# A change to a kernel

A Trainium2 kernel in raw Bass. Each change is traced through the code before it is run; then its result is given, and at the end why.

## The inputs

From the reference program:

~~~python
kernel_name = 'mk_xattn_seq_d2_seqx_r8_9d7c83'
~~~

The reference program's inputs, by name, type and shape:

~~~text
x: float32 [32, 64, 128]
ctx_768: float32 [32, 64, 96]
L0_xattn_Wq1: float32 [128, 1024]
L0_xattn_Wk1: float32 [128, 1024]
L0_xattn_Wv1: float32 [128, 1024]
L0_xattn_Wo1: float32 [1024, 128]
L0_xattn_bo1: float32 [128]
L0_xattn_Wq2: float32 [128, 1024]
L0_xattn_Wk2: float32 [96, 1024]
L0_xattn_Wv2: float32 [96, 1024]
L0_xattn_Wo2: float32 [1024, 128]
L0_xattn_bo2: float32 [128]
L0_xattn_Wp: float32 [128, 1024]
L0_xattn_bp: float32 [1024]
L0_xattn_Wf: float32 [512, 128]
L0_xattn_bf: float32 [128]
L0_xattn_g1: float32 [128]
L0_xattn_b1: float32 [128]
L0_xattn_g2: float32 [128]
L0_xattn_b2: float32 [128]
L0_xattn_g3: float32 [128]
L0_xattn_b3: float32 [128]
L1_xattn_Wq: float32 [128, 128]
L1_xattn_bq: float32 [128]
L1_xattn_Wk: float32 [96, 128]
L1_xattn_bk: float32 [128]
L1_xattn_Wv: float32 [96, 128]
L1_xattn_bv: float32 [128]
L1_xattn_Wo: float32 [128, 128]
L1_xattn_bo: float32 [128]
L1_xattn_ln_g: float32 [128]
L1_xattn_ln_b: float32 [128]
L1_xattn_W1: float32 [128, 512]
L1_xattn_b1: float32 [512]
L1_xattn_W2: float32 [512, 128]
L1_xattn_b2: float32 [128]
~~~

## The kernel

This version passes the check below. Parts that the changes do not touch are left out, as marked.

~~~python
import concourse.bass as bass
from concourse import mybir
from contextlib import ExitStack
F32 = mybir.dt.float32
F32R = mybir.dt.float32r
ACT = mybir.ActivationFunctionType
ALU = mybir.AluOpType
AX = mybir.AxisListType
B, N, D, C = 32, 64, 128, 96
H, DH = 16, 64
H1 = D // H
FF = 4 * D
EPS = 1e-5
ROWS = 128
TILES = B * N // ROWS
T = 2
GB = T * ROWS // N
GR = T * ROWS
GROUPS = TILES // T
PAIRS = H // 2
BANK = 512
SELF, CROSS, GEGLU, CROSS2, FFN = range(5)
# ... lines 23 to 36 stand in the diff
class Step:
    def __init__(self, phase, first, turn=None, turns=1):
        self.phase, self.first, self.turn, self.turns = phase, first, turn, turns
        self.parity = first % 2
    def ahead(self, k):
        if self.first + k < GROUPS:
            return Step(self.phase, self.first + k, self.turn, self.turns)
        assert self.turn is None
        return Step(self.phase + 1, self.first + k - GROUPS) if self.phase + 1 < PHASES else None
    def before(self):
        if self.first > 0:
            return Step(self.phase, self.first - 1, self.turn, self.turns)
        return Step(SELF, GROUPS - 1) if self.phase == CROSS else None
    def is_group(self, phase, first):
        return self.turn is None and self.phase == phase and self.first == first
    def at(self, scale, offset=0):
        if self.turn is None:
            return self.first * scale + offset
        return self.turn * (2 * scale) + (self.first * scale + offset)
class Counts:
    def __init__(self):
        self.total, self.value, self.uses, self.start = {}, {}, [], {}
# ... lines 59 to 64 stand in the diff
    def tick(self, name, key, n=1):
        self.total[name] = self.total.get(name, 0) + n
# ... lines 67 to 75 stand in the diff
                self.tick(name, (p, g))
            if (p in (SELF, CROSS) and (p, g) != (SELF, 0)) or (p == GEGLU and g < 2):
# ... lines 78 to 88 left out
    def p(self, p, g, which=None):
# ... lines 90 to 93 left out
        kind = "proj" if p in (SELF, CROSS) else "up"
# ... lines 95 to 101 left out
    def group(self, p, g):
        self.start[("act", p, g)] = self.total["act"]
        self.start[("dve", p, g)] = self.total["dve"]
# ... lines 105 to 138 stand in the diff
                for i in (2, 3):
                    self.use("pt", p, g - 1, i)
# ... lines 141 to 173 left out
    def softmax(self, p, g, t):
        for name in ("max", "shifted", "exp"):
            self.tick(name, (p, g, t))
        if p != CROSS2:
            for name in ("scores", "sums", "recip", "probs"):
                self.tick(name, (p, g, t))
# ... lines 180 to 192 left out
    def at(self, name, step, *rest, kind=None):
        head = (name,) if kind is None else (name, kind)
        tail = rest if kind is None else (rest or (0,))
        return self.linear(lambda g: self.value[(*head, step.phase, g, *tail)], step)
    def start_of(self, name, step):
        return self.linear(lambda g: self.start[(name, step.phase, g)], step)
    def bank(self, kind, step, i=0):
        return self.uses.index((kind, step.phase, step.first, i)) % 3
def attention_blocks(nc, w, out):
    cnt = Counts()
    ctx = ExitStack()
    with ctx:
        def sb(name, shape, dt=F32):
            return ctx.enter_context(nc.sbuf_tensor(name, shape, dt))
        def ps(name, shape):
            return ctx.enter_context(nc.psum_tensor(name, shape, F32))
        def sem(name):
            return ctx.enter_context(nc.semaphore(name))
        rows = sb("rows", [ROWS, TILES * D])
        rows2 = sb("rows2", [ROWS, TILES * D])
        ident = sb("ident", [128, 128])
        headmask = sb("headmask", [128, H])
        eightmask = sb("eightmask", [128, H // 2])
        fourmask = sb("fourmask", [128, H // 4])
# ... lines 217 to 223 stand in the diff
        w1_s = [sb(f"w1_{n}", [D, FF], F32R) for n in "hr"]
        wf = sb("wf", [128, FF // 128, D])
# ... lines 226 to 240 left out
        cT = [sb(f"cT{n}", [C, GR]) for n in range(2)]
        src = [[sb(f"src{n}{m}", [D, GR], F32R) for m in "hr"] for n in range(2)]
# ... lines 243 to 249 stand in the diff
        sm = sb("sm", [ROWS, T, H])
        rc = sb("rc", [ROWS, T, H])
# ... lines 252 to 254 left out
        raw = {SELF: {"q": pr[0][:, :], "k": pr[1][:, :], "v": pt[0][:, :, :].rearrange("p a n -> p (a n)")},
               CROSS: {"q": rows2[:, 0:H * DH], "k": rows2[0:C, H * DH:2 * H * DH],
                       "v": hid[0][0:C, :, :].rearrange("p a n -> p (a n)")}}
        qT, kT = ([sb(f"{m}T{n}", [D, GR]) for n in range(2)] for m in "qk")
# ... lines 259 to 264 stand in the diff
        BIAS = 100
        FIRST_VECTORS = {G1: "L0_xattn_g1", B1_: "L0_xattn_b1"}
# ... lines 267 to 270 left out
        scp = ps("scp", [128, 4, BANK])
        stage = [ps(f"stage{n}", [128, BANK]) for n in range(3)]
        out0p = ps("out0p", [128, BANK])
        full = sem("stage_full")
        act = sem("stage_copied_act")
        dve = sem("stage_copied_dve")
# ... lines 277 to 281 left out
        recip = sem("recip")
        probs = sem("probs")
# ... lines 284 to 286 left out
        out0 = sem("out0")
# ... lines 288 to 298 left out
        gelued = sem("gelued")
        masked = sem("masked")
# ... lines 301 to 306 stand in the diff
        high_self = sem("high_self")
        rest_self = sem("rest_self")
        high_v = sem("high_v")
        high_cross = sem("high_cross")
        rest_cross = sem("rest_cross")
        loaded_w = [{k: sem(f"loaded_w{k}{p}") for k in "kqvo"} for p in (SELF, CROSS)]
# ... lines 313 to 345 left out
        def home(kind, step, i=0):
# ... lines 347 to 356 left out
        def far(s):
            starts = s.turn is None and s.first == GROUPS - 1 and s.phase in (CROSS, CROSS2)
            three = s.ahead(3) if starts or s.phase in (GEGLU, FFN) else None
# ... lines 360 to 364 left out
        def halves(ap):
            return ap.rearrange("p (h n) -> p h n", n=N)
# ... lines 367 to 371 left out
        def value_copy(s, u, b):
            t, i = divmod(u, 2)
# ... lines 374 to 380 stand in the diff
                with nc.allow_non_contiguous_dma(reason="vectors of at most 1024 values"):
                    eng.dma_start(cols[:, dst:dst + v.shape[1]], v).then_inc(signal, 16)
            else:
                eng.dma_start(bias[:, dst - BIAS, :], w[name][None, :].to_broadcast([128, D])).then_inc(signal, 16)
        block = ctx.enter_context(nc.Block())
        @block.sync
        def _(sp):
            x = w["x"].rearrange("b n d -> (b n) d").rearrange("(t p) d -> p t d", p=ROWS)
            def load_rows(first, n, signal):
                sp.dma_start(rows[:, first * D:(first + n) * D].rearrange("p (t d) -> p t d", d=D),
# ... lines 391 to 397 stand in the diff
            load_rows(0, T, loaded_rows[0])
# ... lines 399 to 447 left out
        def _(pe):
            def stage_for(group, kind, step, i=0):
# ... lines 450 to 457 left out
                if group is not None and (group.phase in (GEGLU, FFN) or group.is_group(CROSS2, 0)):
                    into = n - cnt.start[("uses", group.phase, group.first)]
                    if into == 2 and cnt.uses[n - 3][0] != "down":
                        pe.wait_ge(dve, cnt.start_of("dve", group))
                    if into < 3:
                        return bank
                elif group is None and n < 3:
# ... lines 465 to 471 stand in the diff
                    pe.wait_ge(dve, cnt.at("dve", Step(p, g, turn, turns), i, kind=kind))
                return bank
            def keep_warm(bank, n):
                for _ in range(n):
                    nc.tensor.matmul(bank[:, 0:128], ident[:, :], ident[:, :], start=True, stop=True)
            def three(dst, weights, moving, start=True):
# ... lines 478 to 481 left out
            def x_step(s, group):
# ... lines 483 to 493 left out
            def proj_step(s, group, which=range(8)):
# ... lines 495 to 509 left out
            def p_step(s, group, which=range(4)):
# ... lines 511 to 535 left out
            def v_step(s, group):
# ... lines 537 to 539 left out
                for b in range(GB):
                    for e in range(2):
                        last = nc.tensor.matmul(bank[64 * e:64 * e + 64, b * N:(b + 1) * N],
                                                cT[s.parity][:, b * N:(b + 1) * N],
# ... lines 544 to 552 stand in the diff
                        for b in range(2):
                            n = slice((2 * t + b) * N, (2 * t + b + 1) * N)
# ... lines 555 to 557 left out
            def cross2_scores_step(s, before):
# ... lines 559 to 564 left out
                for t in range(T):
                    for b in range(2):
                        for r in range(4):
                            q = slice(32 * r, 32 * r + 32)
                            last = nc.tensor.matmul(scp[64 * b:64 * b + 64, r, t * 4 * N:(t + 1) * 4 * N],
# ... lines 570 to 576 stand in the diff
                if s.is_group(CROSS, 0):
# ... lines 578 to 592 stand in the diff
                        a = 4 * c + q
                        last = nc.tensor.transpose(scp[:, 2 * t + c, q * 128:(q + 1) * 128],
                                                   pr[t][:, a * 128:(a + 1) * 128], ident[:, :])
                    last.then_inc(turned, 1)
            def cross2_turn_step(s, t):
                for c in range(2):
# ... lines 599 to 603 left out
                    for q in range(4):
                        a = 4 * c + q
                        last = nc.tensor.transpose(bank[:, q * 128:(q + 1) * 128],
# ... lines 607 to 613 stand in the diff
                pe.wait_ge(pt_dve, cnt.at("pt_dve", s, t))
                for m in range(PAIRS // 2):
                    for b in range(2):
                        for e in range(2):
                            for i in range(2):
                                h = slice(64 * i, 64 * i + 64)
                                last = nc.tensor.matmul(
                                    banks[i][64 * e:64 * e + 64, m * ROWS + b * N:m * ROWS + (b + 1) * N],
                                    vt[h, 2 * t + b, (2 * m + e) * DH:(2 * m + e + 1) * DH],
# ... lines 623 to 643 stand in the diff
                    if s.is_group(CROSS2, 0):
                        pe.wait_ge(dve, cnt.at("dve", Step(GEGLU, GROUPS - 1), kind="down"))
# ... lines 646 to 661 left out
            def wo_step(s, group):
# ... lines 663 to 667 left out
                last.then_inc(full, 1)
            def group(s):
# ... lines 670 to 710 stand in the diff
                        cross2_turn_step(before, 1)
# ... lines 712 to 755 left out
            keep_warm(out0p, WARM_UP)
            x_step(Step(SELF, 0), None)
# ... lines 758 to 770 stand in the diff
                    last = copy(xT[s.parity][:, :], bank[:, 0:GR])
                else:
                    g = {SELF: G1, CROSS: G2, GEGLU: G3, FFN: G4}[s.phase]
                    if s.is_group(CROSS, 0):
                        sc.wait_ge(loaded_small, 16 * len(VECTORS))
                    last = nc.scalar.activation(xT[s.parity][:, :], bank[:, 0:GR], ACT.Identity,
                                                scale=cols[:, g:g + 1], bias=cols[:, g + 1:g + 2])
# ... lines 778 to 785 stand in the diff
                    last = copy(ctx_src[s.parity][0][:, :], cT[s.parity][:, :])
                last.then_inc(high, 1)
            def p_step(s, which=range(4)):
# ... lines 789 to 795 stand in the diff
                elif s.phase == CROSS2:
                    sc.wait_ge(full, cnt.at("full", s, kind="qk"))
# ... lines 798 to 813 left out
            def exp_step(s, t):
                sc.wait_ge(shifted, cnt.at("shifted", s, t))
                nc.scalar.activation(pr[t][:, :], pr[t][:, :], ACT.Exp, scale=scale[s.phase]).then_inc(exped, 1)
            def load_table(function):
                nc.scalar.activation(seen_act[:, :], ident[:, 0:1], function)
            def pt_step(s, t):
                sc.wait_ge(turned, cnt.at("turned", s, t, 0))
                copy(pt[t][:, 0:4, :], scp[:, 2 * t, :].rearrange("p (q n) -> p q n", q=4)).then_inc(pt_act, 1)
            def cross2_pt_step(s, t):
                for c in range(2):
                    sc.wait_ge(full, cnt.at("full", s, 2 * t + c, kind="pt"))
                    copy(pt[t][:, 4 * c:4 * c + 4, :],
                         home("pt", s, 2 * t + c)[:, :].rearrange("p (q n) -> p q n", q=4)).then_inc(act, 1)
# ... lines 827 to 836 stand in the diff
                w = H * DH // n
                for c in which or range(n):
                    copy(to[:, c * w:(c + 1) * w], raw[p][key][:, c * w:(c + 1) * w]).then_inc(signal, 1)
            def at_step(s):
                sc.wait_ge(full, cnt.at("full", s, kind="at"))
                copy(attT[:, :], home("at", s)[:, 0:GR]).then_inc(act, 1)
# ... lines 843 to 890 stand in the diff
                        cross2_pt_step(before, 1)
# ... lines 892 to 924 left out
            sc.wait_ge(loaded_first, 16 * len(FIRST_VECTORS))
            x_step(Step(SELF, 0))
            high_step(SELF, "q", high_self, 2, (1,))
# ... lines 928 to 933 stand in the diff
            def rest_step(key, c, n):
                of = {"q": wq_s, "k": wk_s, "v": wv_s}[key][SELF]
                at = slice(c * (H * DH // n), (c + 1) * (H * DH // n))
                nc.vector.tensor_tensor(of[1][:, at], raw[SELF][key][:, at], of[0].bitcast(F32)[:, at],
                                        ALU.subtract).then_inc(rest_self, 1)
            def stats_step(s):
# ... lines 940 to 951 left out
            def norm_step(s, turned=None):
# ... lines 953 to 964 left out
            def p_step(s, which=range(4)):
# ... lines 966 to 972 stand in the diff
                elif s.phase == CROSS2 and which[0] == 0:
                    ve.wait_ge(full, cnt.at("full", s, kind="v"))
# ... lines 975 to 988 left out
            def max_step(s, t):
                ve.wait_ge(scores, cnt.at("scores", s, t))
                sc3 = scp[:, 2 * t:2 * t + 2, :].rearrange("p c (h n) -> p (c h) n", n=N)
                nc.vector.tensor_reduce(mx[:, t, :], sc3, AX.X, ALU.max).then_inc(maxed, 1)
            def shift_step(s, t):
                sc3 = scp[:, 2 * t:2 * t + 2, :].rearrange("p c (h n) -> p (c h) n", n=N)
                ve.wait_ge(maxed, cnt.at("max", s, t))
                nc.vector.tensor_tensor(halves(pr[t][:, :]), sc3, mx[:, t, :, None].to_broadcast([ROWS, H, N]),
                                        ALU.subtract).then_inc(shifted, 1)
            def cross2_max_step(s, t):
                ve.wait_ge(scores, cnt.at("scores", s))
                nc.vector.tensor_reduce(mx[:, t, :].rearrange("p (r h) -> p r h", h=4), quarters(t), AX.X, ALU.max)\
                    .then_inc(maxed, 1)
# ... lines 1002 to 1008 left out
            def cross2_norm_step(s):
                ve.wait_ge(out0, cnt.at("out0", s))
                o = out0p[:, 0:T * H * (H1 + 1)].rearrange("p (x v) -> p x v", v=H1 + 1)
                r = rc[:, :, :].rearrange("p t h -> p (t h)")[:, :, None]
                nc.vector.reciprocal(r, o[:, :, H1:H1 + 1]).then_inc(normr, 1)
                ve.wait_ge(normr, cnt.at("norm", s))
                nc.vector.tensor_tensor(att[:, :, :].rearrange("p t (h v) -> p (t h) v", v=H1), o[:, :, 0:H1],
                                        r.to_broadcast([ROWS, T * H, H1]), ALU.mult).then_inc(atted, 1)
            def sum_step(s, t):
                ve.wait_ge(exped, cnt.at("exp", s, t))
                nc.vector.tensor_reduce(sm[:, t, :], halves(pr[t][:, :]), AX.X, ALU.add).then_inc(summed, 1)
                ve.wait_ge(summed, cnt.at("sums", s, t))
# ... lines 1021 to 1031 stand in the diff
                                      scp[:, 2 * t + 1, :].rearrange("p (q n) -> p q n", q=4)).then_inc(pt_dve, 1)
# ... lines 1033 to 1039 stand in the diff
                nc.vector.tensor_tensor(row_slice(rows2, s, 0, T).rearrange("p (t d) -> p t d", t=T),
                                        bank[:, 0:GR].rearrange("p (t d) -> p t d", t=T),
                                        bias[:, None, BO3, :].to_broadcast([ROWS, T, D]), ALU.add).then_inc(dve, 1)
            def group(s):
# ... lines 1044 to 1104 stand in the diff
                    if before:
                        wo_step(before)
# ... lines 1107 to 1139 left out
            for c in range(2):
                ve.wait_ge(high_self, 3 + c)
                rest_step("k", c, 2)
            ve.wait_ge(loaded_w[SELF]["v"], 16)
            nc.vector.tensor_copy(wv_s[SELF][0][:, :], raw[SELF]["v"]).then_inc(high_v, 1)
# ... lines 1145 to 1150 stand in the diff
            nc.gpsimd.memset(ident[:, :], 0.0).then_inc(made_ident, 1)
            gp.wait_ge(made_ident, 1)
# ... lines 1153 to 1155 left out
            def rstd_step(s):
                gp.wait_ge(epsed, cnt.at("rstd", s))
                nc.gpsimd.tensor_tensor(rstd[s.parity][:, :], veps[s.parity][:, :], neghalf[:, :], ALU.pow)\
                    .then_inc(rooted, 1)
            def bias_step(s):
# ... lines 1161 to 1186 left out
            def norm_step(s, turned):
                if turned:
                    gp.wait_ge(full, cnt.at("full", turned, kind="x"))
                gp.wait_ge(rooted, cnt.at("rstd", s))
                nc.gpsimd.tensor_tensor(xn[:, :, :], row_slice(rows, s, 0, T).rearrange("p (t d) -> p t d", t=T),
                                        mv[s.parity][:, :, 0:1].to_broadcast([ROWS, T, D]), ALU.subtract)                    .then_inc(centred, 1)
                gp.wait_ge(centred, cnt.at("centred", s))
                nc.gpsimd.tensor_tensor(xn[:, :, :], xn[:, :, :], rstd[s.parity][:, :, None].to_broadcast([ROWS, T, D]),
                                        ALU.mult).then_inc(normed, 1)
            def weight_step(key, n):
                high_part, rest_part = {"q": wq_s, "k": wk_s, "v": wv_s}[key][CROSS]
# ... lines 1198 to 1203 stand in the diff
                nc.gpsimd.tensor_tensor(rest_part[:, :], whole[:, :], high_part.bitcast(F32)[:, :],
                                        ALU.subtract).then_inc(rest_w, 1)
            def mask_step(s):
                gp.wait_ge(act, cnt.at("act", s, kind="qk"))
# ... lines 1208 to 1217 left out
            def group(s):
                one, two = s.ahead(1), s.ahead(2)
                three = far(s)
# ... lines 1221 to 1237 stand in the diff
                    if s.is_group(CROSS, 1):
# ... lines 1239 to 1246 stand in the diff
                    if one and one.phase == CROSS2:
                        mask_step(one)
# ... lines 1249 to 1274 left out
            gp.wait_ge(made_vb, 2)
            for n in range(2):
                for e in range(2):
                    one = (e + 1) * (H1 + 1) - 1
# ... lines 1279 to 1284 stand in the diff
    import numpy as _np
    import concourse.bacc as _bacc
# ... lines 1287 to 1299 left out
~~~

## The check

Each version is built for the chip and then run in the instruction-level simulator with its race detector on. The run must end, and the outputs must be finite and agree with the reference within bounds. A version can fail by a data race, a semaphore race, a deadlock, NaN or inf, wrong values, a read of memory that it has not written, or a refusal by the build. The simulator fills memory that was never written with NaN and refuses most reads of bytes that still belong to an earlier tile.

## Change 1, to the kernel above

~~~diff
--- before.py
+++ after.py
@@ -23,14 +23,15 @@
 PHASES = 5
 WARM_UP = 9
 WITH_CTX = (CROSS, CROSS2)
-PROJ_BY_DVE = (1, 7)
-def copiers(kind, i):
+def proj_by_dve(p, g):
+    return (1, 7) if p == SELF and g < 2 else ()
+def copiers(kind, p, g, i):
     if kind == "proj":
-        return (0, 1) if i in PROJ_BY_DVE else (1, 0)
+        return (0, 1) if i in proj_by_dve(p, g) else (1, 0)
     if kind == "val":
+        return (2, 0) if i == 2 else (1, 1)
+    if kind == "av":
         return 1, 1
-    if kind == "av":
-        return (1, 0) if i % 2 == 0 else (0, 1)
     if kind in ("x", "qk", "at", "up1", "pt"):
         return 1, 0
     return 0, 1
@@ -59,6 +60,10 @@
         self.x(SELF, 0)
         self.p(SELF, 0)
         self.x(SELF, 1)
+        for t in range(T):
+            self.softmax(SELF, 0, t)
+        self.p(SELF, 1)
+        self.vals(SELF, 0, range(3))
         for p in range(PHASES):
             for g in range(GROUPS):
                 self.group(p, g)
@@ -67,9 +72,13 @@
         self.value[(name, *key)] = self.total[name]
     def use(self, kind, p, g, i=0):
         self.tick("full", (kind, p, g, i))
-        for name, n in zip(("act", "dve"), copiers("up1" if kind == "up" and p == FFN else kind, i)):
+        for name, n in zip(("act", "dve"), copiers("up1" if kind == "up" and p == FFN else kind, p, g, i)):
             self.tick(name, (kind, p, g, i), n)
-        self.uses.append((kind, p, g, i))
+        if kind != "av":
+            self.uses.append((kind, p, g, i))
+    def vals(self, p, g, which):
+        for i in which:
+            self.use("val", p, g, i)
     def x(self, p, g):
         if p != CROSS2:
             for name in ("stats", "mean", "rstd", "biased"):
@@ -105,34 +114,26 @@
         self.start[("uses", p, g)] = len(self.uses)
         one, two = Step(p, g).ahead(1), Step(p, g).ahead(2)
         if p in (SELF, CROSS):
-            before, last = Step(p, g).before(), one.phase == GEGLU
-            if before:
-                for i in (2, 3):
-                    self.use("av", before.phase, before.first, i)
-            for t in range(T):
-                self.softmax(p, g, t)
-            if not last:
-                self.p(one.phase, one.first)
-            for i in range(2):
-                self.use("val", p, g, i)
-            if last:
-                self.p(one.phase, one.first, (0,))
-            self.use("val", p, g, 2)
-            if last:
-                self.p(one.phase, one.first, (1,))
             for t in range(T):
                 self.turned(p, g, t)
+            self.vals(p, g, (3,))
             for i in (0, 1):
                 self.use("av", p, g, i)
-            self.use("val", p, g, 3)
-            if last:
+            self.x(two.phase, two.first)
+            for i in (2, 3):
+                self.use("av", p, g, i)
+            if one.phase != GEGLU:
+                self.vals(one.phase, one.first, range(3))
+                for t in range(T):
+                    self.softmax(one.phase, one.first, t)
+            if one.phase == GEGLU:
                 self.p(one.phase, one.first, (2, 3))
-            self.x(two.phase, two.first)
-            if last:
-                for i in (2, 3):
-                    self.use("av", p, g, i)
-            self.tick("out0", (p, g))
-            self.tick("added", (p, g))
+            elif two.phase == GEGLU:
+                self.p(two.phase, two.first, (0, 1))
+            else:
+                self.p(two.phase, two.first)
+            for name in ("out_turned", "out_copied", "out0", "added"):
+                self.tick(name, (p, g))
         elif p == CROSS2:
             last = one.phase != CROSS2
             if g > 0:
@@ -217,7 +218,6 @@
         wq_s = [[sb(f"wq_of{p}{n}", [D, H * DH], F32R) for n in "hr"] for p in (SELF, CROSS)]
         wk_s = [[sb(f"wk_of{p}{n}", [k, H * DH], F32R) for n in "hr"] for p, k in ((SELF, D), (CROSS, C))]
         wv_s = [[sb(f"wv_of{p}{n}", [k, H * DH], F32R) for n in "hr"] for p, k in ((SELF, D), (CROSS, C))]
-        wo_w = [sb(f"wo_of{p}", [128, PAIRS, D]) for p in (SELF, CROSS)]
         wp = sb("wp", [D, 2 * FF])
         wp_s = [sb(f"wp_{n}", [D, 2 * FF], F32R) for n in "hr"]
         w1 = sb("w1", [D, FF])
@@ -243,7 +243,7 @@
         ctx_src = [[sb(f"ctx_src{n}{m}", [C, GR], F32R) for m in "hr"] for n in range(2)]
         heads_of = [sb(f"{m}_of_heads", [128, PAIRS, GR]) for m in "qk"]
         vt = sb("vt", [128, GB, PAIRS * DH])
-        ot = sb("ot", [128, PAIRS // 2, 2, T, ROWS])
+        ot_h, ot_r = (sb(f"ot_{n}", [128, PAIRS // 2, 2, T, ROWS], F32R) for n in "hr")
         masked_k = sb("masked_k", [D, 2, H, N])
         pr = [sb(f"pr{t}", [ROWS, H * N]) for t in range(T)]
         mx = sb("mx", [ROWS, T, H])
@@ -259,6 +259,12 @@
         vb = [sb(f"vb{n}", [128, GB, PAIRS, 2 * (H1 + 1)]) for n in range(2)]
         att = sb("att", [ROWS, T, D])
         attT = sb("attT", [D, GR])
+        def chunks_of(ap):
+            return ap.rearrange("p (a d) -> p a d", d=D)
+        wo_s = [[chunks_of(m[:, :]) for m in wp_s], [chunks_of(m[:, :]) for m in wq_s[SELF]]]
+        for p in (SELF, CROSS):
+            raw[p]["o"] = chunks_of(masked_k[:, p, :, :].rearrange("p h n -> p (h n)"))
+        outT = attT
         G1, B1_, G2, B2_, G3, B3_, G4, B4_ = range(8)
         BQ, BK, BP, BF1 = 8, 9, 10, 18
         BO1, BO2, BFF, BO3, BV, BLAST = range(6)
@@ -301,6 +307,10 @@
         normr = sem("normr")
         atted = sem("atted")
         made_wv = sem("made_wv")
+        out_turned = sem("out_turned")
+        out_copied = sem("out_copied")
+        high_o = sem("high_o")
+        rest_o = sem("rest_o")
         added = sem("added")
         centred = sem("centred")
         loaded_rows = [sem("loaded_rows0"), sem("loaded_rows1"), sem("loaded_rows_rest")]
@@ -374,7 +384,7 @@
             return vt[64 * i:64 * i + 64, 2 * t + b, :], home("val", s, u)[64 * b:64 * b + 64, :]
         def av_copy(s, u):
             t, i = divmod(u, 2)
-            return ot[:, :, i, t, :], home("av", s, u)[:, :].rearrange("p (m n) -> p m n", m=PAIRS // 2)
+            return ot_h[:, :, i, t, :], scp[:, 2 * t + i, :].rearrange("p (m n) -> p m n", m=PAIRS // 2)
         def load_vector(eng, dst, name, signal):
             if dst < BIAS:
                 v = w[name].rearrange("(c p) -> p c", p=128)
@@ -391,7 +401,7 @@
                              x[:, first:first + n, :]).then_inc(signal, 16)
             def load_weight(p, key):
                 if key == "o":
-                    dst, s = wo_w[p][:, :, :], w[f"L0_xattn_Wo{p + 1}"].rearrange("(a p) d -> p a d", p=128)
+                    dst, s = raw[p][key], w[f"L0_xattn_Wo{p + 1}"].rearrange("(a p) d -> p a d", p=128)
                 else:
                     dst, s = raw[p][key], w[f"L0_xattn_W{key}{p + 1}"]
                 sp.dma_start(dst, s).then_inc(loaded_w[p][key], 16)
@@ -465,7 +475,7 @@
                     return bank
                 kind, p, g, i = cnt.uses[n - 3]
                 turn, turns = (group.turn, group.turns) if group is not None else (None, 1)
-                a, v = copiers("up1" if kind == "up" and p == FFN else kind, i)
+                a, v = copiers("up1" if kind == "up" and p == FFN else kind, p, g, i)
                 if a:
                     pe.wait_ge(act, cnt.at("act", Step(p, g, turn, turns), i, kind=kind))
                 if v:
@@ -544,9 +554,13 @@
                                                 wv1_by_parity[:, e, :, :], start=True, stop=True)
                 last.then_inc(full, 1)
             def scores_step(s, t):
+                before = s.before()
                 if t == 0:
                     pe.wait_ge(act, cnt.at("act", s, 7, kind="proj"))
-                    pe.wait_ge(dve, cnt.at("dve", s, PROJ_BY_DVE[-1], kind="proj"))
+                    if proj_by_dve(s.phase, s.first):
+                        pe.wait_ge(dve, cnt.at("dve", s, 7, kind="proj"))
+                if before:
+                    pe.wait_ge(dve, cnt.at("dve", before, 2 * t + 1, kind="av"))
                 for a in range(PAIRS):
                     for e in range(2):
                         h = slice(64 * e, 64 * e + 64)
@@ -570,7 +584,7 @@
                                                     qT[s.parity][q, (2 * t + b) * N:(2 * t + b + 1) * N],
                                                     masked_keys(s)[q, 2 * t + b, :, :], start=True, stop=True)
                 last.then_inc(scores, 1)
-            def val_step(s, which):
+            def val_step(s, which, group=None):
                 k = kdim[s.phase]
                 if s.is_group(SELF, 0):
                     pe.wait_ge(rest_self, 5)
@@ -578,15 +592,15 @@
                     pe.wait_ge(rest_cross, 3)
                 for u in which:
                     t, i = divmod(u, 2)
-                    bank = stage_for(s, "val", s, u)
+                    bank = stage_for(group or s, "val", s, u)
                     last = three(bank[:, :], [m[0:k, t * ROWS:(t + 1) * ROWS] for m in keys_of(s)],
                                  [m[0:k, :].rearrange("p (m i d) -> p m i d", i=2, d=2 * DH)[:, :, i, :]
                                   for m in wv_s[s.phase]])
                     last.then_inc(full, 1)
             def turn_step(s, t):
-                if s.is_group(CROSS, GROUPS - 1) and t == 1:
+                if s.is_group(CROSS, GROUPS - 1):
                     pe.wait_ge(shifted, cnt.at("shifted", s, t))
-                    keep_warm(scp[:, 2 * t, :], 5)
+                    keep_warm(scp[:, 2 * t, :], 10 - 5 * t)
                 pe.wait_ge(probs, cnt.at("probs", s, t))
                 for c in range(2):
                     for q in range(4):
@@ -607,7 +621,7 @@
                                                    pr[t][:, a * 128:(a + 1) * 128], ident[:, :])
                     last.then_inc(full, 1)
             def av_step(s, t):
-                banks = [stage_for(s, "av", s, 2 * t + i) for i in range(2)]
+                banks = [scp[:, 2 * t + i, :] for i in range(2)]
                 pe.wait_ge(act, cnt.at("act", s, 2 * t + 1, kind="val"))
                 pe.wait_ge(dve, cnt.at("dve", s, 2 * t + 1, kind="val"))
                 pe.wait_ge(pt_act, cnt.at("pt_act", s, t, 0))
@@ -623,21 +637,30 @@
                                     pt[t][h, 4 * e + m, b * N:(b + 1) * N], start=True, stop=True)
                                 if (m, b, e) == (PAIRS // 2 - 1, 1, 1):
                                     last.then_inc(full, 1)
-            def out_step(s, t, pairs=range(PAIRS)):
+            def out_step(s, i):
                 before = s.before()
-                if t == 0 and pairs[0] == 0:
+                if i == 0:
                     if before:
                         pe.wait_ge(added, cnt.at("added", before))
                     if s.first == 0:
-                        pe.wait_ge(loaded_w[s.phase]["o"], 16)
-                if pairs[0] == 0:
-                    pe.wait_ge(act, cnt.at("act", s, 2 * t, kind="av"))
-                    pe.wait_ge(dve, cnt.at("dve", s, 2 * t + 1, kind="av"))
-                for a in pairs:
-                    last = nc.tensor.matmul(out0p[:, t * D:(t + 1) * D], ot[:, a // 2, a % 2, t, :],
-                                            wo_w[s.phase][:, a, :], start=(a == 0), stop=(a == PAIRS - 1))
-                if t == 1:
-                    last.then_inc(out0, 1)
+                        pe.wait_ge(rest_o, 1 + s.phase)
+                pe.wait_ge(dve, cnt.at("dve", s, 2 + i, kind="av"))
+                wh, wr = wo_s[s.phase]
+                for m in range(PAIRS // 2):
+                    a = 2 * m + i
+                    mh, mr = (o[:, m, i, :, :].rearrange("p t r -> p (t r)") for o in (ot_h, ot_r))
+                    nc.tensor.matmul(out0p[:, 0:GR], wh[:, a, :], mh, start=(i == 0 and m == 0), stop=False)
+                    nc.tensor.matmul(out0p[:, 0:GR], wh[:, a, :], mr, start=False, stop=False)
+                    last = nc.tensor.matmul(out0p[:, 0:GR], wr[:, a, :], mh, start=False,
+                                            stop=(i == 1 and m == PAIRS // 2 - 1))
+                if i == 1:
+                    last.then_inc(out_turned, 1)
+            def out_turn_step(s):
+                pe.wait_ge(out_copied, cnt.at("out_copied", s))
+                for t in range(T):
+                    last = nc.tensor.transpose(out0p[:, GR + t * D:GR + (t + 1) * D], outT[:, t * ROWS:(t + 1) * ROWS],
+                                               ident[:, :])
+                last.then_inc(out0, 1)
             def cross2_out_step(s, t):
                 if t == 0:
                     pe.wait_ge(dve, cnt.at("dve", s, kind="v"))
@@ -670,41 +693,38 @@
                 one, two = s.ahead(1), s.ahead(2)
                 if s.phase in (GEGLU, FFN) or s.is_group(CROSS2, 0):
                     pe.wait_ge(act, cnt.start_of("act", s))
-                    pe.wait_ge(dve, cnt.start_of("dve", s) - 1)
+                    pe.wait_ge(dve, cnt.start_of("dve", s) - (0 if s.is_group(GEGLU, 0) else 1))
                 if s.phase in (SELF, CROSS):
-                    before, last = s.before(), one.phase == GEGLU
                     if s.is_group(CROSS, 0):
                         pe.wait_ge(loaded_ffn, 16 * 8)
-                    if before:
-                        av_step(before, 1)
-                        out_step(before, 0, range(4, 8))
-                    scores_step(s, 1)
-                    if before:
-                        out_step(before, 1)
-                    if not last:
-                        proj_step(one, s)
-                    val_step(s, (0, 1))
-                    if last:
-                        p_step(one, s, (0,))
-                        val_step(s, (2,))
+                    if one.phase == GEGLU:
+                        val_step(s, (3,))
                         turn_step(s, 0)
-                        p_step(one, s, (1,))
                     else:
                         turn_step(s, 0)
-                        val_step(s, (2,))
+                        val_step(s, (3,))
                     turn_step(s, 1)
                     av_step(s, 0)
-                    val_step(s, (3,))
-                    if last:
+                    x_step(two, s)
+                    av_step(s, 1)
+                    if one.phase == GEGLU:
                         p_step(one, s, (2, 3))
+                        out_step(s, 0)
+                        out_step(s, 1)
+                        out_turn_step(s)
+                        return
+                    val_step(one, range(3), s)
+                    scores_step(one, 0)
+                    out_step(s, 0)
+                    scores_step(one, 1)
+                    out_step(s, 1)
+                    if two.phase == GEGLU:
+                        p_step(two, s, (0, 1))
+                        out_turn_step(s)
                     else:
-                        scores_step(one, 0)
-                    x_step(two, s)
-                    out_step(s, 0, range(4))
-                    if last:
-                        av_step(s, 1)
-                        out_step(s, 0, range(4, 8))
-                        out_step(s, 1)
+                        proj_step(two, s, range(2))
+                        out_turn_step(s)
+                        proj_step(two, s, range(2, 8))
                 elif s.phase == CROSS2:
                     before, last = s.before(), one.phase != CROSS2
                     if before:
@@ -758,13 +778,20 @@
             keep_warm(out0p, WARM_UP // 2)
             proj_step(Step(SELF, 0), None)
             x_step(Step(SELF, 1), None)
-            scores_step(Step(SELF, 0), 0)
+            for t in range(T):
+                scores_step(Step(SELF, 0), t)
+            proj_step(Step(SELF, 1), None)
+            val_step(Step(SELF, 0), range(3))
             each_group(pe, group)
         @block.scalar
         def _(sc):
             def copy(dst, s):
                 return nc.scalar.activation(dst, s, ACT.Copy)
             def x_step(s):
+                x_turned_step(s)
+                if s.phase != CROSS2:
+                    x_high_step(s)
+            def x_turned_step(s):
                 sc.wait_ge(full, cnt.at("full", s, kind="x"))
                 bank = home("x", s)
                 if s.phase == CROSS2:
@@ -778,8 +805,7 @@
                 if s.phase in WITH_CTX:
                     last = copy(cT[s.parity][:, :], bank[0:C, GR:2 * GR])
                 last.then_inc(act, 1)
-                if s.phase == CROSS2:
-                    return
+            def x_high_step(s):
                 sc.wait_ge(act, cnt.at("act", s, kind="x"))
                 last = copy(src[s.parity][0][:, :], xT[s.parity][:, :])
                 if s.phase == CROSS:
@@ -789,7 +815,7 @@
                 par = s.parity
                 if s.phase in (SELF, CROSS):
                     for i in which:
-                        if i in PROJ_BY_DVE:
+                        if i in proj_by_dve(s.phase, s.first):
                             continue
                         sc.wait_ge(full, cnt.at("full", s, i, kind="proj"))
                         copy(*proj_copy(s, i)).then_inc(act, 1)
@@ -827,10 +853,18 @@
             def val_step(s, which):
                 for u in which:
                     sc.wait_ge(full, cnt.at("full", s, u, kind="val"))
-                    copy(*value_copy(s, u, 0)).then_inc(act, 1)
+                    for b in range(copiers("val", s.phase, s.first, u)[0]):
+                        copy(*value_copy(s, u, b)).then_inc(act, 1)
             def av_step(s, t):
-                sc.wait_ge(full, cnt.at("full", s, 2 * t, kind="av"))
-                copy(*av_copy(s, 2 * t)).then_inc(act, 1)
+                for i in range(2):
+                    sc.wait_ge(full, cnt.at("full", s, 2 * t + i, kind="av"))
+                    copy(*av_copy(s, 2 * t + i)).then_inc(act, 1)
+            def out_step(s):
+                sc.wait_ge(out_turned, cnt.at("out_turned", s))
+                copy(outT[:, :], out0p[:, 0:GR]).then_inc(out_copied, 1)
+            def high_out_step(p):
+                sc.wait_ge(loaded_w[p]["o"], 16)
+                copy(wo_s[p][0], raw[p]["o"]).then_inc(high_o, 1)
             def high_step(p, key, signal, n=1, which=None):
                 to = {"q": wq_s, "k": wk_s, "v": wv_s}[key][p][0]
                 sc.wait_ge(loaded_w[p][key], 16)
@@ -843,48 +877,43 @@
             def group(s):
                 one, two = s.ahead(1), s.ahead(2)
                 if s.phase in (SELF, CROSS):
-                    before, last = s.before(), one.phase == GEGLU
-                    if not before:
-                        p_step(one, (0,))
-                    exp_step(s, 0)
-                    if before:
-                        av_step(before, 1)
-                    if last:
-                        val_step(s, (0,))
-                        exp_step(s, 1)
-                        val_step(s, (1,))
-                        load_table(ACT.Gelu)
-                        p_step(one, (0,))
-                        val_step(s, (2,))
+                    if one.phase == GEGLU:
+                        val_step(s, (3,))
                         pt_step(s, 0)
-                        p_step(one, (1,))
                     else:
-                        if before:
-                            p_step(one, (0,))
-                        exp_step(s, 1)
-                        p_step(one, range(1, 8))
-                        val_step(s, (0, 1))
                         pt_step(s, 0)
-                        val_step(s, (2,))
+                        val_step(s, (3,))
                     pt_step(s, 1)
                     av_step(s, 0)
-                    val_step(s, (3,))
-                    if last:
+                    x_turned_step(two)
+                    av_step(s, 1)
+                    if one.phase == GEGLU:
+                        x_high_step(two)
                         p_step(one, (2, 3))
-                    x_step(two)
-                    if s.is_group(SELF, 3):
-                        high_step(CROSS, "q", high_cross)
-                    if s.is_group(SELF, 4):
-                        high_step(CROSS, "k", high_cross)
-                    if s.is_group(SELF, GROUPS - 2):
-                        high_step(CROSS, "v", high_cross)
+                        out_step(s)
+                        return
+                    val_step(one, range(3))
+                    x_high_step(two)
+                    for key, first in (("q", 3), ("k", 4), ("v", 5)):
+                        if s.is_group(SELF, first):
+                            high_step(CROSS, key, high_cross)
+                    if s.is_group(SELF, 6):
+                        high_out_step(CROSS)
                     if s.is_group(CROSS, 0):
                         sc.wait_ge(loaded_ffn, 16 * 8)
                         copy(wp_s[0][:, :], wp[:, :]).then_inc(high_w, 1)
                     if s.is_group(CROSS, 1):
                         copy(w1_s[0][:, :], w1[:, :]).then_inc(high_w, 1)
-                    if last:
-                        av_step(s, 1)
+                    exp_step(one, 0)
+                    out_step(s)
+                    if two.phase == GEGLU:
+                        exp_step(one, 1)
+                        load_table(ACT.Gelu)
+                        p_step(two, (0, 1))
+                    else:
+                        p_step(two, range(2))
+                        exp_step(one, 1)
+                        p_step(two, range(2, 8))
                 elif s.phase == CROSS2:
                     before, last = s.before(), one.phase != CROSS2
                     if before:
@@ -928,6 +957,12 @@
             high_step(SELF, "k", high_self, 2)
             p_step(Step(SELF, 0), range(8))
             x_step(Step(SELF, 1))
+            p_step(Step(SELF, 1), range(1))
+            exp_step(Step(SELF, 0), 0)
+            p_step(Step(SELF, 1), range(1, 5))
+            exp_step(Step(SELF, 0), 1)
+            p_step(Step(SELF, 1), range(5, 8))
+            val_step(Step(SELF, 0), range(3))
             each_group(sc, group)
         @block.vector
         def _(ve):
@@ -966,7 +1001,7 @@
                 par = s.parity
                 if s.phase in (SELF, CROSS):
                     for i in which:
-                        if i not in PROJ_BY_DVE:
+                        if i not in proj_by_dve(s.phase, s.first):
                             continue
                         ve.wait_ge(full, cnt.at("full", s, i, kind="proj"))
                         nc.vector.tensor_copy(*proj_copy(s, i)).then_inc(dve, 1)
@@ -1021,11 +1056,15 @@
                 nc.vector.reciprocal(rc[:, t, :], sm[:, t, :]).then_inc(recip, 1)
             def val_step(s, which):
                 for u in which:
+                    if not copiers("val", s.phase, s.first, u)[1]:
+                        continue
                     ve.wait_ge(full, cnt.at("full", s, u, kind="val"))
                     nc.vector.tensor_copy(*value_copy(s, u, 1)).then_inc(dve, 1)
             def av_step(s, t):
-                ve.wait_ge(full, cnt.at("full", s, 2 * t + 1, kind="av"))
-                nc.vector.tensor_copy(*av_copy(s, 2 * t + 1)).then_inc(dve, 1)
+                for i in range(2):
+                    ve.wait_ge(act, cnt.at("act", s, 2 * t + i, kind="av"))
+                    of, bank = av_copy(s, 2 * t + i)
+                    nc.vector.tensor_tensor(ot_r[:, :, i, t, :], bank, of.bitcast(F32), ALU.subtract).then_inc(dve, 1)
             def pt_step(s, t):
                 ve.wait_ge(turned, cnt.at("turned", s, t, 1))
                 nc.vector.tensor_copy(pt[t][:, 4:8, :],
@@ -1033,7 +1072,7 @@
             def out_step(s):
                 ve.wait_ge(out0, cnt.at("out0", s))
                 r = row_slice(rows, s, 0, T)
-                nc.vector.tensor_tensor(r, out0p[:, 0:T * D], r, ALU.add).then_inc(added, 1)
+                nc.vector.tensor_tensor(r, out0p[:, GR:GR + T * D], r, ALU.add).then_inc(added, 1)
             def wo_step(s):
                 ve.wait_ge(full, cnt.at("full", s, kind="wo"))
                 bank = home("wo", s)
@@ -1044,61 +1083,46 @@
                 one, two = s.ahead(1), s.ahead(2)
                 three = far(s)
                 if s.phase in (SELF, CROSS):
-                    before, last = s.before(), one.phase == GEGLU
+                    three = s.ahead(3)
                     if s.is_group(CROSS, 0):
                         ve.wait_ge(loaded_small, 16 * len(VECTORS))
-                    max_step(s, 0)
-                    shift_step(s, 0)
-                    if before:
-                        av_step(before, 1)
+                    if one.phase == GEGLU:
+                        val_step(s, (3,))
+                        pt_step(s, 0)
                     else:
-                        p_step(one, range(4))
-                    sum_step(s, 0)
-                    max_step(s, 1)
-                    shift_step(s, 1)
-                    if last:
-                        val_step(s, (0, 1))
-                        sum_step(s, 1)
-                    elif before:
-                        p_step(one, range(4))
-                    if before:
-                        out_step(before)
-                    if s.is_group(SELF, 0):
-                        ve.wait_ge(loaded_rows[2], 16)
-                    stats_step(two)
-                    if last:
-                        p_step(one, (0,))
-                    else:
-                        sum_step(s, 1)
-                    if last:
-                        val_step(s, (2,))
                         pt_step(s, 0)
-                        p_step(one, (1,))
-                    else:
-                        p_step(one, range(4, 8))
-                        val_step(s, (0, 1))
-                        pt_step(s, 0)
-                        val_step(s, (2,))
+                        val_step(s, (3,))
                     pt_step(s, 1)
+                    stats_step(three)
                     av_step(s, 0)
-                    val_step(s, (3,))
-                    if last:
+                    av_step(s, 1)
+                    if one.phase == GEGLU:
                         p_step(one, (2, 3))
-                        stats_step(three)
-                        av_step(s, 1)
                         out_step(s)
                         norm_step(three, two)
+                        return
+                    val_step(one, (0,))
+                    max_step(one, 0)
+                    shift_step(one, 0)
+                    val_step(one, (1, 2))
+                    max_step(one, 1)
+                    shift_step(one, 1)
+                    for t in range(T):
+                        sum_step(one, t)
+                    out_step(s)
+                    if two.phase == GEGLU:
+                        p_step(two, (0, 1))
                 elif s.phase == CROSS2:
                     before, last = s.before(), one.phase != CROSS2
                     if two.phase == FFN:
                         stats_step(two)
                     cross2_max_step(s, 0)
                     cross2_shift_step(s, 0, before)
-                    cross2_max_step(s, 1)
+                    if before:
+                        cross2_norm_step(before)
                     if not last:
                         p_step(one)
-                    if before:
-                        cross2_norm_step(before)
+                    cross2_max_step(s, 1)
                     cross2_shift_step(s, 1, before)
                     if two.phase == FFN:
                         norm_step(two, one)
@@ -1145,6 +1169,17 @@
             p_step(Step(SELF, 0), range(4, 8))
             ve.wait_ge(high_v, 1)
             rest_step("v", 0, 1)
+            max_step(Step(SELF, 0), 0)
+            shift_step(Step(SELF, 0), 0)
+            p_step(Step(SELF, 1), range(4))
+            max_step(Step(SELF, 0), 1)
+            shift_step(Step(SELF, 0), 1)
+            sum_step(Step(SELF, 0), 0)
+            p_step(Step(SELF, 1), range(4, 8))
+            sum_step(Step(SELF, 0), 1)
+            ve.wait_ge(loaded_rows[2], 16)
+            stats_step(Step(SELF, 2))
+            val_step(Step(SELF, 0), range(3))
             each_group(ve, group, looks_far=True)
         @block.gpsimd
         def _(gp):
@@ -1198,6 +1233,13 @@
                 gp.wait_ge(high_cross, n)
                 nc.gpsimd.tensor_tensor(rest_part[:, :], raw[CROSS][key], high_part.bitcast(F32)[:, :],
                                         ALU.subtract).then_inc(rest_cross, 1)
+            def out_weight_step(p):
+                nc.gpsimd.tensor_tensor(wo_s[p][1], raw[p]["o"], wo_s[p][0].bitcast(F32), ALU.subtract)\
+                    .then_inc(rest_o, 1)
+            def probs_step(s, t):
+                gp.wait_ge(recip, cnt.at("recip", s, t))
+                nc.gpsimd.tensor_tensor(halves(pr[t][:, :]), halves(pr[t][:, :]),
+                                        rc[:, t, :, None].to_broadcast([ROWS, H, N]), ALU.mult).then_inc(probs, 1)
             def ffn_weight_step(n):
                 whole, (high_part, rest_part) = ((wp, wp_s), (w1, w1_s))[n]
                 gp.wait_ge(high_w, n + 1)
@@ -1221,17 +1263,18 @@
                 if s.phase == CROSS2 and two.phase == FFN:
                     rstd_step(two)
                 if s.phase in (SELF, CROSS):
-                    for t in range(T):
-                        gp.wait_ge(recip, cnt.at("recip", s, t))
-                        nc.gpsimd.tensor_tensor(halves(pr[t][:, :]), halves(pr[t][:, :]),
-                                                rc[:, t, :, None].to_broadcast([ROWS, H, N]), ALU.mult).then_inc(probs, 1)
-                    rstd_step(two)
-                    norm_step(two, one)
-                    bias_step(two)
+                    three = s.ahead(3)
+                    rstd_step(three)
+                    if one.phase != GEGLU:
+                        norm_step(three, two)
+                        bias_step(three)
                     rest_step(two)
-                    for n, (key, first) in enumerate((("q", 3), ("k", 4), ("v", GROUPS - 2))):
+                    for n, (key, first) in enumerate((("q", 3), ("k", 4), ("v", 5))):
                         if s.is_group(SELF, first):
                             weight_step(key, n + 1)
+                    if s.is_group(SELF, 6):
+                        gp.wait_ge(high_o, 2)
+                        out_weight_step(CROSS)
                     for n in range(2):
                         if s.is_group(CROSS, n):
                             ffn_weight_step(n)
@@ -1239,8 +1282,9 @@
                         gp.wait_ge(loaded_ffn, 16 * 8)
                         nc.gpsimd.tensor_copy(wv1_by_parity[:, :, :, :],
                                               wv1[:, :].rearrange("p (a e d) -> p e a d", e=2, d=H1)).then_inc(made_wv, 1)
-                    if three:
-                        rstd_step(three)
+                    if one.phase != GEGLU:
+                        for t in range(T):
+                            probs_step(one, t)
                 else:
                     if s.phase == CROSS2 and two.phase == CROSS2:
                         rows_step(two, one)
@@ -1279,6 +1323,15 @@
                     nc.gpsimd.memset(vb[n][64 * e:64 * e + 64, :, :, one:one + 1], 1.0).then_inc(made_vb, 1)
             gp.wait_ge(made_mask, 5)
             gp.wait_ge(made_vb, 6)
+            for t in range(T):
+                probs_step(Step(SELF, 0), t)
+            rstd_step(Step(SELF, 2))
+            norm_step(Step(SELF, 2), Step(SELF, 1))
+            bias_step(Step(SELF, 2))
+            gp.wait_ge(loaded_w[SELF]["o"], 16)
+            nc.gpsimd.tensor_copy(wo_s[SELF][0], raw[SELF]["o"]).then_inc(high_o, 1)
+            gp.wait_ge(high_o, 1)
+            out_weight_step(SELF)
             each_group(gp, group, looks_far=True)
 _OUTS = [((B, N, D), "float32")]
 def kernel(**inputs):
~~~

### Trace

**1. The hunks.**
- `copiers` gains p and g. `val` 2 becomes (2, 0), `av` becomes (1, 1), and DVE takes proj 1 and 7 only in SELF 0 and 1.
- `Counts` gains a longer prologue, `av` leaves `uses`, and the group order is new.
- `wo_w` goes. `wo_s` aliases `wp_s` and `wq_s[SELF]`, raw "o" aliases `masked_k`, and `outT` aliases `attT`.
- `ot` splits into `ot_h` and `ot_r`, both F32R.
- Semaphores `out_turned`, `out_copied`, `high_o` and `rest_o` are new.
- `av` goes to `scp`. `out_step` is transposed, and `out_turn_step` is new.
- PE, ACT, DVE and Pool groups and prologues are pipelined one group deeper. CROSS2 on DVE is reordered.

**2. Sizes.** TILES = 2048/128 = 16 and GROUPS = 8. `wo_w` frees 2·8·128·4 = 8 KiB per partition. `ot` was 4·2·2·128·4 = 8 KiB and becomes 16 KiB, so the net is zero. `wp_s`, `wq_s` and `masked_k[:, p]` each hold 1024 columns, which is 8 chunks of 128.

**3. Do counts match queue order?** For SELF 2, "full" counts val3, av0, av1, x(4), av2, av3, val(3; 0..2), proj(4). PE issues val3, av_step 0, x_step(two), av_step 1, val_step(one), proj 0-1, proj 2-7. Score, turn and out steps signal elsewhere. ACT gives val3 1, av 2, x 1, av 2, vals 1+1+2, proj 8. DVE gives val3 1, av 2+2, vals 1+1+0. For u = 2, ACT loops b over 0 and 1, and DVE takes its `continue`. CROSS 6 ends with up 0, 1; CROSS 7 has val3, av, x, av, up 2, 3 on every queue. The prologue agrees also, with scores before proj(1) and val(0) last.

**4. Stage banks.** With `av` gone, a middle sequence is proj7, val3, x, v0, v1, v2, proj0. v0 reuses proj7's bank, v1 reuses val3's and v2 reuses x's; each wait comes from `copiers(..., p, g, i)`. ACT and DVE share a val bank for u = 0, 1, 3, but they read partitions 0-63 and 64-127, which are different quadrants. Before GEGLU 0 the last uses are up 2 and 3, copied by DVE; the new `0 if s.is_group(GEGLU, 0)` makes PE wait for the whole DVE start count.

**5. Can `av` in `scp` collide?** Banks 2t and 2t+1 last held the turned probabilities. Bank 2t is read by ACT and 2t+1 by DVE; `av_step` waits `pt_act`, and the kept line `pe.wait_ge(pt_dve, cnt.at("pt_dve", s, t))` covers DVE. i selects both row half and bank, so the two row tiles do not share a bank. ACT reads first; DVE then waits act for the same i, so the two readers of one bank are serial. Next, scores(one, t) overwrites: `pe.wait_ge(dve, cnt.at("dve", before, 2 * t + 1, kind="av"))` closes both banks of t. The extra `keep_warm` on bank 0 in CROSS 7 waits `shifted(s, 0)`, after both DVE score reads.

**6. `ot_h`, `ot_r`, `vt`, `pt`.** `out_step(s, 0)` needs u = 0 and 2 and waits DVE av 2; i = 1 needs 1 and 3 and waits av 3. DVE's wait on act carries ACT's write. The next group's ACT overwrite comes after ACT's `out_step(s)` waited `out_turned(s)`, and DVE's comes after the next act. `vt` for one is written after full of val(one), behind av(s, 1) on PE; the Trainium skill's tensor-engine page says matmuls complete in program order. The same order covers `pt`.

**7. Values of the output product.** `ot[:, a//2, a%2]` was paired with chunk a; now a = 2m + i pairs with `[m, i]`. wh·mh + wh·mr + wr·mh accumulates over eight chunks into `out0p[:, 0:256]`, with start only at i = m = 0. The PSUM page warns that another start in the bank clears written bits, but only scores in `scp` come between. `out_turn_step` waits `out_copied`, then writes columns 256-511 of the same bank, after the ACT read ended. Transposing outT [D, rows] gives [rows, D], which is what DVE adds. The next product waits `added(before)`.

**8. Aliased weights.** `wo_s[SELF]` is `wp_s`: its last read is out_step(SELF 7). ACT writes `wp_s[0]` in CROSS 0 after `sc.wait_ge(out_turned, ...)` for SELF 7, and Pool follows through `high_w`. `wo_s[CROSS]` is `wq_s[SELF]`: proj(SELF 7) runs in group 5, and ACT copied its last piece before group 6 writes. Pool waits `high_o` 2. PE's CROSS 0 waits `rest_o` 2. Pool's own increment to `high_o` precedes `rest_o` 1, then PE, then ACT, so wait 1 has one possible setter. `masked_k[:, 0]` and `[:, 1]` are separate DMA targets; the masks come on Pool, after its read.

**9. Does deeper lookahead overwrite operands?** x(two) has s's parity. PE finishes val(s, 3) before x(two), and ACT waits full of x before `xT` and `src`. `heads_of` is single: both scores(one) come before proj(two) on PE. `pr[t]` is rewritten by shift after scores(one, t), behind turn(s, t). `rc` likewise: PE waited probs(s). mv of three shares parity with one, whose norm on Pool precedes probs(s), which precedes the turns and `pt_step` before stats. SELF raw q and k lie in `pr`; DVE finishes its rests first.

**10. Is there a waiting cycle?** In CROSS 6 PE runs up 0, 1 before `out_turn_step`, while DVE waits `out0` before copying them. A bank holds 2·256 columns and `hid` has 4 chunks, so each i takes one bank. Up 0 and 1 reuse v0 and v1, already copied. Thus no cycle. In SELF groups proj 0 and 1 also need only v0 and v1; ACT then reaches exp(one, 1), DVE its sums, then `out_step`. ACT's `out_step` stands before those copies, so `out_copied` arrives. Prologue: exp(0, 1) needs proj 2-4, which need DVE's proj 1, placed before sum(0, 0). It drains.

**11. Pool.** Norm(three, two) waits full of x(two), which PE reaches with probs(s) made a group earlier. In CROSS 7 `bias_step` is skipped and DVE does norm(three), as formerly. Stats(CROSS 0) runs in SELF 5, after rows of SELF 0 were added. The interior of `bias_step` and its vector wait is left out.

**12. CROSS2.** Norm(before) moves ahead of p(one) and max(1). It needs `out0(before)`, which hangs on turned tiles copied by ACT. `maxed` and dve keep their own orders. Most PE lines here are left out, so some doubt stays, but no printed wait closes a ring.

**13. Operands.** Pool touches only SBUF. DVE's new subtract has one PSUM input. The F32R matmuls have F32R on both sides, written as F32R by their producers.

**14. Weighing.** Nothing printed fails. The riskiest access is scores(one, t) over the `av` banks, closed by the DVE wait on av 2t+1; next is `wo_s` in `wp_s`, closed by ACT's `out_turned` wait. The forecast is a pass, with residual doubt on unseen CROSS2 and bias lines.

Verdict before the run: it passes the check (chance of passing: 82 in 100).

### Result

The version failed with a data race.

~~~text
RaceCondition: Single-core race (core 0)
WRITE(ge1) without proper synchronization with prior op READ(ge1) which is DVE instruction #417, but this WRITE is only synchronized with DVE instructions through #416.
Prior Instruction I-7511 : DVE TensorScalarPtr wait:S[gelued]>=4 out=[dt.float32@hid0_set+768:[[1024, 128], [1, 256]]] in=[dt.float32@stage0_set:[[512, 128], [1, 256]], dt.float32@cols_set+13:[[22, 128], [1, 1]], dt.float32@ge1_set:[[256, 128], [1, 256]]] op0=AluOpType.add reverse0=False op1=AluOpType.mult reverse1=False apply_transpose=False is_tensor_scalar_addr=False is_scalar_tensor_tensor=True is_tensor_tensor_scan=False negate_second_output=False  update:S[stage_copied_dve]++1
Current Instruction I-6428 : ACT Activation wait:S[stage_full]>=R[Activation_tmp_6425] out=[dt.float32@ge1_set:[[256, 128], [1, 256]]] in=[dt.float32@stage2_set+256:[[512, 128], [1, 256]], dt.float32@cols_set+15:[[22, 128], [1, 1]], 1, 0] func=ActivationFunctionType.Gelu  update:S[gelued]++1
~~~

## Trying a fix

The message says that ACT's `Gelu` write of `ge1` is ordered only after DVE #416, while DVE #417 reads `ge1`. The reader waits `gelued` >= 4 and has bias column 13 and `hid0` offset 768, so it is up 3 of GEGLU 0. The writer has column 15, up 1 of the next group, most likely GEGLU 1. Its full wait is a register, so it sits in a turned loop. There `is_group` is False because `turn` is not None, and PE keeps the wait at `start - 1`. Before the change av 3 was the last DVE tick of CROSS 7; now up 3 is, so `start - 1` ends at up 2, exactly 416. Up 1 comes before any full wait. The exception of step 4 must hold in the loop as well, so it has to test phase and `first` alone. Mending PE's wait orders ACT through `full`.

~~~diff
--- before.py
+++ after.py
@@ -694,5 +694,5 @@
                 if s.phase in (GEGLU, FFN) or s.is_group(CROSS2, 0):
                     pe.wait_ge(act, cnt.start_of("act", s))
-                    pe.wait_ge(dve, cnt.start_of("dve", s) - (0 if s.is_group(GEGLU, 0) else 1))
+                    pe.wait_ge(dve, cnt.start_of("dve", s) - (0 if s.phase == GEGLU and s.first == 0 else 1))
                 if s.phase in (SELF, CROSS):
                     if s.is_group(CROSS, 0):
~~~

PE now waits for DVE up 3 before it issues up 1 of the next group, so ACT's wait on full carries the read of `ge1`. In later turns the same line also waits for the last DVE count of the previous group. Those increments come before the group's own work in the counts, and `into == 2` likely waits for the same count, so a ring is unlikely. The left-out GEGLU lines and a second, hidden race are the remaining doubt. Chance of passing: 82 in 100.

The patched version passed the check.

The pass bears out that the subtracted 1 was the fault and that the test with `is_group` never took effect for the group in question. The patch cures the fault and keeps the whole change; the patched version was not run on a chip.

In later turns it orders more than this race needs: PE also waits there for the last DVE count before the group, which the subtracted 1 had left out. One wait for up 3 at the end of CROSS 7 in PE's `group` would do. That the writer belongs to GEGLU 1 and that `into == 2` waits for the same count rest partly on left-out lines, as the try's "likely" says.

## Why change 1 failed

The rule is the code's own semaphore order: where ACT's Gelu waits only for `stage_full`, as for up 1 here, PE has to carry DVE's read of the Gelu buffer before it issues the matmul that feeds the overwrite. The Trainium skill's page "Trainium Architecture — The Big Picture" calls unsynchronised access to the same memory by parallel engines a real hazard, so a chip could read wrong values here (not run).

Before the change, av 3 was counted on DVE after up 3, so `start_of("dve", s) - 1` still included the last reader.

The trace in hindsight. Step 4 went wrong. It says the new `0 if s.is_group(GEGLU, 0)` "makes PE wait for the whole DVE start count", assuming the test is true. The printed `return self.turn is None and self.phase == phase and self.first == first` makes it false for any step with a turn. `Step.at` with its `self.turn * (2 * scale)` shows that such steps exist, and no `is_group` call in the printed lines of the passing kernel names GEGLU or FFN.

Step 4 considered only stage banks and never asked who protects the Gelu buffer. Step 14 repeated the error by saying "Nothing printed fails" and by ranking the `scp` banks and `wo_s` as riskiest.

The SBUF sums of step 2 and the queue counts of step 3 recount correctly.

To carry over. When a reordering changes which increment is last before a `start - 1` wait, recount what the subtraction drops. Evaluate any guard meant to fix it with the step object that really reaches it, its `turn` included.
